# A change to a kernel

A Trainium2 kernel in raw Bass. Each change is traced through the code before it is run; then its result is given, and at the end why.

## The inputs

From the reference program:

~~~python
kernel_name = 'mk_adaln_ffn_d2_seqx_r4_dcc8e9'
~~~

The reference program's inputs, by name, type and shape:

~~~text
x: float32 [8, 256, 512]
cond_2048: float32 [8, 512]
L0_cond_W_ih: float32 [512, 1536]
L0_cond_W_hh: float32 [512, 1536]
L0_cond_b_ih: float32 [1536]
L0_cond_b_hh: float32 [1536]
L0_ffn_w_gate_router: float32 [8, 512]
L0_ffn_w_gate_proj: float32 [8, 192, 512]
L0_ffn_w_up_proj: float32 [8, 192, 512]
L0_ffn_w_down_proj: float32 [8, 512, 192]
L1_cond_W_emb: float32 [512, 1024]
L1_cond_b_emb: float32 [1024]
L1_cond_g_norm: float32 [512]
L1_cond_W_qkv: float32 [512, 1536]
L1_cond_g_q: float32 [32]
L1_cond_g_k: float32 [32]
L1_cond_W_out: float32 [512, 512]
L1_ffn_w1: float32 [1408, 512]
L1_ffn_w2: float32 [1408, 512]
L1_ffn_w3: float32 [512, 1408]
~~~

## The kernel

This version passes the check below. Parts that the changes do not touch are left out, as marked.

~~~python
from contextlib import ExitStack
import concourse.bass as bass
from concourse import mybir
F32 = mybir.dt.float32
F16 = mybir.dt.float16
U32 = mybir.dt.uint32
ACT = mybir.ActivationFunctionType
ALU = mybir.AluOpType
AX = mybir.AxisListType
P = 128
D = 512
KT = D // P
T = 256
B = 8
NTOK = T * B
CH = 512
NCH = NTOK // CH
TC = CH // B
# ... lines 19 to 23 left out
H = 16
DH = D // H
# ... lines 26 to 29 left out
SX = 16.0
SWX = SW * SX
# ... lines 32 to 35 left out
        self.arena, self.at = arena, start
# ... lines 37 to 52 left out
def gru_order():
    RZ, N, ALL = (0, 1), (2,), (0, 1, 2)
    def block(ks, js, gates):
        return [(k, j, gates) for j in js for k in ks]
# ... lines 57 to 59 left out
def mixed_net_kernel(nc, xT, condT, wih, whh, bias, wr, wgu, wdn, wemb, avec, gqk, wqkv, wout,
                     w1f, w2f, w3f, w1T, w2T, w3T, consts, out):
    with ExitStack() as ctx:
# ... lines 63 to 68 left out
        bank = [ctx.enter_context(nc.psum_tensor(f"bank{i}", [P, 512], F32)) for i in range(8)]
# ... lines 70 to 80 left out
        ss = sb("ss", [P, 2 * KT, B], F32)
        g16 = sb("g16", [P, KT], F32)
        gam = sb("gam", [P, 3], F32)
        gam2 = sb("gam2", [P, 3], F32)
        bhn = sb("bhn", [P, 2, 4, B], F16)
        bhf = sb("bhf", [P, 4, B], F32)
        cond = sb("cond", [P, KT, B], F32)
        gsum = sb("gsum", [P, NCH, 3], F32)
        thr = sb("thr", [P, 2, 3], F32)
        av = sb("av", [P, 3 * KT], F32)
        gq = sb("gq", [P, 2, DH], F32)
        gg = sb("gg", [P, DH], F32)
        ada = sb("ada", [P, 2, KT, B], F32)
# ... lines 94 to 97 left out
        hx = top.take([T, KT * B], F32)
# ... lines 99 to 102 left out
        girz = m.take([TC + 1, 2, 2 * KT * B], F16)
        gin = m.take([TC + 1, KT * B], F32)
# ... lines 105 to 110 left out
        mv = m.take([2, KT, 4, B], F16)
        H16 = m.take([KT * B], F32)
# ... lines 113 to 150 left out
        with nc.Block() as block:
            @block.sync
            def _(sp):
# ... lines 154 to 157 left out
                sp.dma_start(av[:, :], avec).then_inc(small_in, 16)
# ... lines 159 to 177 left out
            def _(pe):
# ... lines 179 to 193 left out
                def step(n1, n2, s, it):
# ... lines 195 to 199 left out
                    for k, j, gates in ORDER:
                        half, khalf = j // 2, k // 2
                        if gates != (2,) and (half, 0) not in opened:
                            opened.add((half, 0))
# ... lines 204 to 207 left out
                        if 2 in gates and (half, 1) not in opened:
                            opened.add((half, 1))
# ... lines 210 to 213 left out
                        if khalf not in seen:
                            seen.add(khalf)
                            pe.wait_ge(zh_ready[khalf], n1)
                            pe.wait_ge(u_ready[khalf], n1)
                        o = (j % 2) * B
                        for g in gates:
                            for part in range(2):
                                dst = PZ[half][:, :, g, o:o + B] if g < 2 else PN[half][:, :, o:o + B]
# ... lines 222 to 242 left out
            def _(act):
# ... lines 244 to 246 left out
                A.activation(id16[:, :], ident, ACT.Copy, scale=SX).then_inc(consts_done, 1)
                A.activation(sel.rearrange("p a b -> p (a b)"), cstage[:, :], ACT.Copy).then_inc(consts_done, 1)
                A.activation(H16[:, :], cond.rearrange("p a b -> p (a b)"), ACT.Copy, scale=SX).then_inc(h_init, 1)
                A.activation(mv[:, 1, :, 0, :], cond[:, :, :], ACT.Copy, scale=SX).then_inc(h_init, 1)
                for i in range(2 * KT):
# ... lines 252 to 255 left out
                    if i == KT - 1:
                        act.wait_ge(x_in, 16)
                        for k in range(KT):
                            A.activation(xs[:, 0, k, :], xc[:, k, :], ACT.Copy, scale=SX).then_inc(x_hi, 1)
# ... lines 260 to 269 left out
                def read_projections(c):
                    for mt in range(GM):
                        act.wait_ge(gi_mm, c * GM + mt + 1)
                        if mt < 8:
# ... lines 274 to 277 left out
                            A.activation(tmp[:, mt % 2, :], bank[4 + mt % 4][:, :], ACT.Identity,
                                         scale=1 / SX, bias=bgi[:, mt:mt + 1]).then_inc(gi_evac, 1)
                        else:
                            j = mt - 8
                            A.activation(gin[:, 0:TC, j * B:(j + 1) * B],
                                         bank[4 + mt % 4].rearrange("p (t b) -> p t b", b=B), ACT.Identity,
# ... lines 284 to 292 left out
                with act.Fori(0, NCH - 1) as c:
                    steps(c)
                    act.wait_ge(x_in, c * 16 + 32)
                    for k in range(KT):
                        A.activation(xs[:, 0, k, :], xc[:, k, :], ACT.Copy, scale=SX).then_inc(x_hi, 1)
# ... lines 298 to 300 left out
            def _(dve):
# ... lines 302 to 305 left out
                V.tensor_tensor(bgi[:, 0:8], bia[:, 0, 0:8], bia[:, 1, 0:8], ALU.add).then_inc(pads, 1)
                dve.wait_ge(pads, 1)
                V.tensor_scalar(bgi[:, 0:8], bgi[:, 0:8], SW, None, ALU.mult)
                V.tensor_scalar(bgi[:, 8:12], bia[:, 0, 8:12], SWX, None, ALU.mult)
                V.tensor_scalar(bhf[:, :, :], bia[:, 1, 8:12].unsqueeze(2).broadcast_to((P, 4, B)), SW, None,
                                ALU.mult).then_inc(pads, 1)
# ... lines 312 to 319 left out
                for i in range(2 * KT):
                    dve.wait_ge(w_hi, i + 1)
                    w = wihs if i < KT else whhs
                    V.scalar_tensor_tensor(w[:, 1, i % KT].rearrange("p a b -> p (a b)"), raw[:, i % 4, :], SW,
                                           w[:, 0, i % KT].rearrange("p a b -> p (a b)"), ALU.mult,
                                           ALU.subtract).then_inc(w_lo, 1)
                    if i == KT - 1:
                        for k in range(KT):
                            dve.wait_ge(x_hi, k + 1)
                            V.scalar_tensor_tensor(xs[:, 1, k, :], xc[:, k, :], SX, xs[:, 0, k, :], ALU.mult,
# ... lines 330 to 332 left out
                def step(n1, n2, s):
                    u_parts = [mv[:, s % 2, 2 * g:2 * g + 2] for g in range(2)]
                    def sum_rz(g):
# ... lines 336 to 338 left out
                        V.tensor_reduce(rzp[:, :, HALF[g]], PZ[g].rearrange("p a g c -> p g c a"), AX.X,
                                        ALU.add).then_inc(rz_pre[g], 1)
                    def times_r(g):
                        dve.wait_ge(rz_act[g], n1)
                        dve.wait_ge(n_mm[g], n1)
                        V.tensor_tensor(n5[:, HALF[g], 0:4], PN[g].rearrange("p a c -> p c a"),
                                        rz[:, 0, HALF[g]].unsqueeze(2).broadcast_to((P, 16, 4)),
                                        ALU.mult).then_inc(n_read[g], 1)
                    def one_minus_z(g):
                        V.tensor_scalar(om[:, HALF[g]], rz[:, 1, HALF[g]], -SX, SX, ALU.mult,
                                        ALU.add).then_inc(om_ready[g], 1)
                    def sum_n(g):
                        dve.wait_ge(n_read[g], n2)
                        V.tensor_reduce(npre[:, HALF[g]], n5[:, HALF[g]], AX.X, ALU.add).then_inc(n_pre[g], 1)
                    def form_u(g):
                        dve.wait_ge(n_act[g], n1)
                        V.tensor_tensor(uf[:, HALF[g]], nn[:, HALF[g]], om[:, HALF[g]], ALU.mult).then_inc(u_f32[g], 1)
                        V.tensor_tensor(u_parts[g][:, :, 2], halves(nn[:, HALF[g]]), halves(om[:, HALF[g]]),
                                        ALU.mult).then_inc(u_hi[g], 1)
# ... lines 358 to 373 left out
                def split_projections(c):
                    for mt in range(8):
                        g0, j = mt // 4, mt % 4
                        col = slice(g0 * 32 + j * B, g0 * 32 + (j + 1) * B)
                        src = tmp[:, mt % 2, :].rearrange("p (t b) -> p t b", b=B)
# ... lines 379 to 384 left out
                    V.tensor_reduce(gsum[:, c, :], wal[:, :, :], AX.X, ALU.add,
# ... lines 386 to 397 left out
                with dve.Fori(0, NCH - 1) as c:
                    steps(c)
                    for k in range(KT):
                        dve.wait_ge(x_hi, c * KT + KT + k + 1)
                        V.scalar_tensor_tensor(xs[:, 1, k, :], xc[:, k, :], SX, xs[:, 0, k, :], ALU.mult,
# ... lines 403 to 406 left out
            def _(pool):
# ... lines 408 to 417 left out
                def step(n1, n2, s, t):
                    for g in range(2):
# ... lines 420 to 423 left out
                        G.tensor_tensor(z_parts[:, :, 0], halves(rz[:, 1, HALF[g]]), halves(H16[:, HALF[g]]),
                                        ALU.mult).then_inc(zh_hi[g], 1)
                        G.tensor_tensor(zh[:, HALF[g]], rz[:, 1, HALF[g]], H16[:, HALF[g]],
                                        ALU.mult).then_inc(zh_f32[g], 1)
# ... lines 428 to 433 left out
                    G.tensor_tensor(H16[:, :], uf[:, :], zh[:, :], ALU.add).then_inc(h_new, 1)
# ... lines 435 to 482 left out
        ss_mm, gam_mm, prep = sem("ss_mm"), sem("gam_mm"), sem("prep")
# ... lines 484 to 496 left out
        def chunk_of_states(c, k):
            return hx[:, bass.ts(c, TC), k * B:(k + 1) * B]
        def tb(a):
            return a.rearrange("p (t b) -> p t b", b=B)
        with nc.Block() as block:
# ... lines 502 to 519 left out
            def _(pe):
# ... lines 521 to 531 left out
                def scale_and_shift():
                    pe.wait_ge(we_in, 16)
                    SS = bank[2][:, 0:2 * KT * B].rearrange("p (m b) -> p m b", b=B)
                    for mt in range(2 * KT):
                        for k in range(KT):
                            mm = nc.tensor.matmul(SS[:, mt, :], wel[:, k, mt * P:(mt + 1) * P], cond[:, k, :],
                                                  start=(k == 0), stop=(k == KT - 1))
                    mm.then_inc(ss_mm, 1)
                def chunk(c, first, last):
# ... lines 541 to 558 left out
                        for a in range(2):
                            n = 0
                            for w_, h_ in ((0, 0), (0, 1), (1, 0)):
                                for k in range(KT):
                                    mm = nc.tensor.matmul(bank[2 * a + mt % 2][:, :], wgus[:, w_, mt, a, k, :],
                                                          hc[:, h_, k, :], start=(n == 0), stop=(n == 3 * KT - 1))
                                    n += 1
                        mm.then_inc(gate_mm, 1)
                        if mt == 0:
                            pe.wait_ge(wp_done, c + 1)
                            WT = bank[7].bitcast(F16)[0:2 * E, 0:CH]
                            for st in range(4):
                                mm = nc.tensor.transpose(WT[:, st * P:(st + 1) * P], wp[:, st, :], id1[:, :])
                            mm.then_inc(wT_mm, 1)
                            pe.wait_ge(wT_done, c + 1)
                        pe.wait_ge(hf_done, c * FM + mt)
                        nc.tensor.matmul(bank[6][:, :], sel[:, mt, :], wT[:, :], start=True, stop=True)\
                            .then_inc(wb_mm, 1)
                    pe.wait_ge(hid_lo, c * FM + FM)
                    for j in range(KT):
                        if j < 2:
                            pe.wait_ge(down_out, c * KT + j)
                        else:
                            pe.wait_ge(down_out, c * KT + (j - 1))
                        n = 0
                        for mt in range(FM):
                            for w_, h_ in ((0, 0), (0, 1), (1, 0)):
                                mm = nc.tensor.matmul(bank[4 + j % 2][:, :], wdns[:, w_, mt, j * P:(j + 1) * P],
                                                      hid[:, h_, mt, :], start=(n == 0), stop=(n == 3 * FM - 1))
                                n += 1
                        mm.then_inc(down_mm, 1)
                        if last:
# ... lines 591 to 599 stand in the diff
                chunk(NCH - 1, False, True)
            @block.scalar
            def _(act):
                A = nc.scalar
                def split_states(c):
                    for k in range(KT):
                        A.activation(tb(hc[:, 0, k, :]), chunk_of_states(c, k), ACT.Copy).then_inc(hc_hi, 1)
                def split_weights(mt):
                    act.wait_ge(raw2_in[mt % 3], 32 * (mt // 3 + 1))
                    A.activation(wgus[:, 0, mt].rearrange("p a k f -> p (a k f)"), gul[:, mt % 3, :], ACT.Copy,
                                 scale=SW).then_inc(gu_hi, 1)
                    A.activation(wdns[:, 0, mt, :], dnl[:, mt % 3, :], ACT.Copy, scale=SW).then_inc(gu_hi, 1)
                def chunk(c, first, last):
                    act.wait_ge(top_dif, 2 * c + 2)
                    A.activation(pr[:, :, :], dif[:, :, :], ACT.Sigmoid, scale=1 / SWX).then_inc(probs, 1)
                    for mt in range(FM + 1):
                        if first and mt + 2 < FM:
                            split_weights(mt + 2)
                        if mt < FM:
                            act.wait_ge(gate_mm, c * FM + mt + 1)
                            A.activation(sg[:, mt % 2, :], bank[mt % 2][:, :], ACT.Sigmoid, scale=1 / SWX)\
                                .then_inc(sig_done, 1)
                        if mt == 0:
                            act.wait_ge(wT_mm, c + 1)
                            A.activation(wT[0:2 * E, :], bank[7].bitcast(F16)[0:2 * E, 0:CH], ACT.Copy)\
                                .then_inc(wT_done, 1)
                        if mt >= 1:
                            act.wait_ge(hf_done, c * FM + mt)
                            if mt == 1:
                                act.wait_ge(down_mm, c * KT)
                            A.activation(hid[:, 0, mt - 1, :], hf[:, (mt - 1) % 2, :], ACT.Copy).then_inc(hid_hi, 1)
                    if not last:
# ... lines 632 to 634 left out
                def squares(c, ks):
                    for k in ks:
# ... lines 637 to 668 left out
            def _(dve):
# ... lines 670 to 675 left out
                def split_weights(mt):
                    dve.wait_ge(gu_hi, 2 * mt + 1)
                    V.scalar_tensor_tensor(wgus[:, 1, mt].rearrange("p a k f -> p (a k f)"), gul[:, mt % 3, :], SW,
                                           wgus[:, 0, mt].rearrange("p a k f -> p (a k f)"), ALU.mult,
                                           ALU.subtract).then_inc(gu_lo, 1)
                    dve.wait_ge(gu_hi, 2 * mt + 2)
                    V.scalar_tensor_tensor(wdns[:, 1, mt, :], dnl[:, mt % 3, :], SW, wdns[:, 0, mt, :], ALU.mult,
                                           ALU.subtract).then_inc(gu_lo, 1)
                def route(c):
                    dve.wait_ge(score_mm, c + 1)
                    V.tensor_reduce(sc[:, :, :], bank[7][:, 0:64].rearrange("p (s a e) -> p s e a", s=4, a=2), AX.X,
                                    ALU.add).then_inc(scores, 1)
# ... lines 688 to 700 left out
                    for st in range(4):
                        V.tensor_scalar(w1st[:, st, :], iota, ixf[:, st, 0:1], pr[:, st, 0:1], ALU.is_equal,
                                        ALU.mult).then_inc(wts_a, 1)
                        V.tensor_scalar(w2nd[:, st, :], iota, ixf[:, st, 1:2], pr[:, st, 1:2], ALU.is_equal,
                                        ALU.mult).then_inc(wts_a, 1)
                    dve.wait_ge(wts_a, 8 * c + 8)
                    V.tensor_tensor(wgt[:, :, :], w1st[:, :, :], w2nd[:, :, :], ALU.add).then_inc(wts, 1)
# ... lines 708 to 711 left out
                def down(c, j):
                    dve.wait_ge(down_mm, c * KT + j + 1)
                    V.scalar_tensor_tensor(chunk_of_states(c, j), tb(bank[4 + j % 2][:, :]), 1 / SWX,
                                           tb(xr[:, j, :]), ALU.mult, ALU.add).then_inc(down_out, 1)
                def low_qkv(k):
                    dve.wait_ge(wq_hi, k + 1)
                    V.scalar_tensor_tensor(wqs[:, 1, k, :], wql[:, k, :], SW, wqs[:, 0, k, :], ALU.mult,
                                           ALU.subtract).then_inc(wq_lo, 1)
                def invert_x(c):
                    dve.wait_ge(rms_done, c + 1)
                    V.reciprocal(rinv[:, c * CH:(c + 1) * CH], rms[:, c % 2, :]).then_inc(rinv_done, 1)
                def prepare(j):
                    if j == 0:
                        low_qkv(0)
                        low_qkv(1)
                    if j == 1:
                        low_qkv(2)
                        low_qkv(3)
                        dve.wait_ge(wo_in, 16)
                        for k in range(KT):
                            V.tensor_tensor(wol[:, k, k * P:(k + 1) * P], wol[:, k, k * P:(k + 1) * P], ident,
                                            ALU.add).then_inc(wo_unit, 1)
                        dve.wait_ge(gam_mm, 1)
                        V.tensor_reduce(gam[:, :], bank[3][:, 0:3 * NCH].rearrange("p (c w) -> p w c", w=3), AX.X,
                                        ALU.add).then_inc(prep, 1)
                        dve.wait_ge(prep, 1)
                        V.tensor_scalar(gam2[:, :], gam[:, :], 1 / WN, 1e-8, ALU.mult, ALU.add).then_inc(prep, 1)
                        dve.wait_ge(prep, 2)
                        V.tensor_scalar(thr[:, 0, :], gam2[:, :], 0.5, None, ALU.mult)
                        V.tensor_scalar(thr[:, 1, :], gam2[:, :], -0.5, None, ALU.mult)
                        V.tensor_scalar(g16[:, :], av[:, 2 * KT:3 * KT], SX, None, ALU.mult)
                        V.tensor_tensor(gg[:, :], gq[:, 0, :], gq[:, 1, :], ALU.mult).then_inc(prep, 1)
                    if j == 2:
                        invert_x(0)
# ... lines 746 to 761 stand in the diff
                        if first and mt + 2 < FM:
                            split_weights(mt + 2)
                        if mt < FM:
                            dve.wait_ge(sig_done, c * FM + mt + 1)
                            V.scalar_tensor_tensor(ga[:, :], bank[mt % 2][:, :], 1 / SWX, sg[:, mt % 2, :], ALU.mult,
                                                   ALU.mult).then_inc(ga_done, 1)
                            dve.wait_ge(ga_done, c * FM + mt + 1)
                            V.scalar_tensor_tensor(gb[:, :], bank[2 + mt % 2][:, :], 1 / SW, ga[:, :], ALU.mult,
                                                   ALU.mult).then_inc(gb_done, 1)
                            dve.wait_ge(gb_done, c * FM + mt + 1)
                            dve.wait_ge(wb_mm, c * FM + mt + 1)
                            V.tensor_tensor(hf[:, mt % 2, :], bank[6][:, :], gb[:, :], ALU.mult).then_inc(hf_done, 1)
                        if mt >= 1:
                            dve.wait_ge(hid_hi, c * FM + mt)
                            V.tensor_tensor(hid[:, 1, mt - 1, :], hf[:, (mt - 1) % 2, :], hid[:, 0, mt - 1, :],
                                            ALU.subtract).then_inc(hid_lo, 1)
                    dve.wait_ge(xr_in, 16 * c + 16)
                    for j in range(KT):
                        if j == KT - 1 and not last:
                            split_states(c + 1)
                        if last:
# ... lines 783 to 790 stand in the diff
                                       ALU.subtract).then_inc(wr_done, 1)
                split_states(0)
                split_weights(0)
                split_weights(1)
                chunk(0, True, False)
                with dve.Fori(1, NCH - 1) as c:
                    chunk(c, False, False)
                chunk(NCH - 1, False, True)
            @block.gpsimd
            def _(pool):
                for c in range(NCH):
                    last = c == NCH - 1
                    pool.wait_ge(sqx_done, c * KT + (KT - 1 if last else KT))
                    nc.gpsimd.tensor_tensor(sqx[:, 0, :], sqx[:, 0, :], sqx[:, 1, :], ALU.add).then_inc(add_done, 1)
                    if not last:
                        nc.gpsimd.tensor_tensor(sqx[:, 2, :], sqx[:, 2, :], sqx[:, 3, :], ALU.add).then_inc(add_done, 1)
                    pool.wait_ge(add_done, 2 * c + (1 if last else 2))
                    nc.gpsimd.tensor_tensor(sqx[:, 0, :], sqx[:, 0, :], sqx[:, 2, :], ALU.add).then_inc(sumx_done, 1)
        S = T
        o2p = Mem(arena, ARENA - 4 * NTOK * KT).take([2, KT, NTOK], F16)
        m = Mem(arena, start_c)
        xnf = m.take([KT, S], F32)
        xn = m.take([2, KT, S], F16)
        qkr = m.take([4, D], F32)
        sqk = m.take([2, D], F32)
        ssk = m.take([4, H], F32)
        rmsk = m.take([4, H], F32)
        rk = m.take([4, H], F32)
        stk = m.take([4, H, 3 * DH], F16)
        qs = m.take([H, S], F16)
        ks = m.take([H, S], F16)
        vr = m.take([2, D], F32)
        vh = m.take([2, H, DH + 1], F16)
        vl = m.take([2, H, DH + 1], F16)
        mxs = m.take([2, H], F32)
# ... lines 826 to 830 left out
        of = m.take([2, H, DH], F32)
        oTp = m.take([2, KT, S], F16)
        KC = SX * SX
        SPLIT = (1, 0, 3, 2)
        PROJECT_AT = {0: 0, 1: 1, 2: 2, 3: 3, 5: 4, 7: 5}
# ... lines 836 to 841 left out
        vzero = sem("vzero")
# ... lines 843 to 857 left out
        def O_bank(q4):
            return bank[q4 % 2][:, 0:2 * 4 * (DH + 1)].rearrange("p (q h d) -> p q h d", q=2, h=4)
        with nc.Block() as block:
            @block.sync
            def _(sp):
# ... lines 863 to 868 left out
                with sp.Fori(0, B - 1) as b:
                    load_max(b + 1)
            @block.tensor
            def _(pe):
                def project(b, i, first=False):
                    if i == 0:
                        pe.wait_ge(xn_lo, b + 1)
                    if i < 2 and not first:
                        pe.wait_ge(o2_lo, 2 * b + i - 1)
                    elif i >= 2:
                        pe.wait_ge(qkv_out, 6 * b + i - 1)
                    half = i // 2 if i < 4 else i - 4
                    col = (i % 2 if i < 4 else 2) * D
                    n = 0
                    for w_, x_ in ((0, 0), (0, 1), (1, 0)):
                        for k in range(KT):
                            mm = nc.tensor.matmul(bank[5 + i % 2][:, :], xn[:, x_, k, half * P:(half + 1) * P],
                                                  wqs[:, w_, k, col:col + D], start=(n == 0), stop=(n == 3 * KT - 1))
                            n += 1
                    mm.then_inc(qkv_mm, 1)
# ... lines 889 to 901 left out
                def scores(b, h, first=False):
# ... lines 903 to 909 left out
                    for qt in range(2):
                        mm = nc.tensor.matmul(bank[4 + 3 * (h % 2)][:, qt * S:(qt + 1) * S],
                                              qs[0:96, h, qt * P:(qt + 1) * P], ks[0:96, h, :], start=True, stop=True)
                    mm.then_inc(s_mm, 1)
                def turn_max(b):
                    pe.wait_ge(max_done, H * b + H)
                    nc.tensor.transpose(bank[7][0:32, 0:P], mxs.rearrange("p q h -> p (q h)"), ident)\
                        .then_inc(mT_mm, 1)
                def scores_t(b, h, first=False):
# ... lines 919 to 924 left out
                    for kt in range(2):
                        mm = nc.tensor.matmul(bank[2 + h % 2][:, kt * S:(kt + 1) * S], ks[0:97, h, kt * P:(kt + 1) * P],
                                              qs[0:97, h, :], start=True, stop=True)
                    mm.then_inc(st_mm, 1)
                def values(b, h):
                    if h == 0:
                        pe.wait_ge(v_done, 2 * b + 2)
                    if h % 4 == 0:
                        pe.wait_ge(oTl_done, 4 * b + h // 4 + 1)
                    pe.wait_ge(pl_done, H * b + h + 1)
                    for qt in range(2):
                        n = 0
                        for kt in range(2):
                            for p_, v_ in ((ph, vh), (ph, vl), (pl, vh)):
                                mm = nc.tensor.matmul(O_bank(h // 4)[:, qt, h % 4, :],
                                                      p_[:, h % 3, kt, qt * P:(qt + 1) * P], v_[:, kt, h, :],
                                                      start=(n == 0), stop=(n == 5))
                                n += 1
                    mm.then_inc(av_head, 1)
                def turn_out(b, q4):
                    pe.wait_ge(o_done, 4 * b + q4 + 1)
                    for qt in range(2):
                        mm = nc.tensor.transpose(bank[q4 % 2][:, qt * P:(qt + 1) * P],
                                                 of[:, qt, 4 * q4:4 * q4 + 4, :].rearrange("p h d -> p (h d)"), ident)
                    mm.then_inc(oT_mm, 1)
                def project_out(b, jp, last):
                    if jp == 0:
                        pe.wait_ge(oTl_done, 4 * b + 6)
                    pe.wait_ge((qs_done, ks_done)[jp], 4 * b + (4 if last else 8))
                    for a in range(2):
                        j = 2 * jp + a
                        n = 0
                        for w_, x_ in ((0, 0), (0, 1), (1, 0)):
                            for k in range(KT):
                                mm = nc.tensor.matmul(bank[5 + jp][:, a * S:(a + 1) * S],
                                                      wos[:, w_, k, j * P:(j + 1) * P], oTp[:, x_, k, :],
                                                      start=(n == 0), stop=(n == 3 * KT - 1))
                                n += 1
# ... lines 963 to 974 stand in the diff
                            for i in MAX_AT.get(h, ()):
                                scores(b + 1, i)
                        values(b, h)
                    if not last:
                        scores(b + 1, 15)
                    turn_out(b, 3)
                    if not last:
                        turn_max(b + 1)
                    project_out(b, 0, last)
                    if not last:
                        scores_t(b + 1, 0)
                        scores_t(b + 1, 1)
                    project_out(b, 1, last)
                for i in range(6):
# ... lines 989 to 998 stand in the diff
                with pe.Fori(0, B - 1) as b:
                    batch(b, False)
                batch(B - 1, True)
            @block.scalar
            def _(act):
                A = nc.scalar
                def norm_x(b):
                    act.wait_ge(xnt_done, b + 1)
                    for k in range(KT):
                        A.activation(xnf[:, k, :], xnf[:, k, :], ACT.Identity, scale=ada[:, 0, k, bass.ds(b, 1)],
                                     bias=ada[:, 1, k, bass.ds(b, 1)]).then_inc(xnf_done, 1)
                    act.wait_ge(xnf_done, KT * b + KT)
                    A.activation(xn[:, 0], xnf[:, :, :], ACT.Copy).then_inc(xn_hi, 1)
                def take_out(b, i):
                    act.wait_ge(qkv_mm, 6 * b + i + 1)
                    A.activation(qkr[:, i, :] if i < 4 else vr[:, i - 4, :], bank[5 + i % 2][:, :], ACT.Copy,
                                 scale=1 / SWX if i < 4 else 1 / SW).then_inc(qkv_out, 1)
                def root(b):
                    act.wait_ge(ssk_done, 4 * b + 4)
                    A.activation(rmsk[:, :, :], ssk[:, :, :], ACT.Sqrt, scale=1 / DH, bias=epsb[:, :])\
                        .then_inc(rmsk_done, 1)
                def high_qk(b, n):
                    i = SPLIT[n]
                    if i % 2:
                        act.wait_ge(qk_unit, 4 * b + i + 1)
                    else:
                        act.wait_ge(q_gain, 2 * b + i // 2 + 1)
                    A.activation(stk[:, i, :, 0:DH], heads_of(qkr[:, i, :]), ACT.Copy).then_inc(qk_hi, 1)
                def stack(b, g):
                    act.wait_ge(ks_mm, 4 * b + g + 1)
                    A.activation(ks[0:96, 4 * g:4 * g + 4, :].rearrange("p h s -> p (h s)"),
                                 bank[6].bitcast(F16)[0:96, :], ACT.Copy).then_inc(ks_done, 1)
                def turn_max(b):
                    act.wait_ge(mT_mm, b + 1)
                    A.activation(mT[0:32, :], bank[7][0:32, 0:P], ACT.Copy, scale=-1 / KC).then_inc(mT_done, 1)
                def high_v(b):
                    for vt in range(2):
                        act.wait_ge(qkv_out, 6 * b + 5 + vt)
                        A.activation(vh[:, vt, :, 0:DH], heads_of(vr[:, vt, :]), ACT.Copy).then_inc(vh_done, 1)
                def softmax(b, h):
# ... lines 1039 to 1041 left out
                    A.activation(pf[:, h % 3, :], bank[2 + h % 2][:, :], ACT.Exp, scale=DH ** -0.5 / KC)\
                        .then_inc(exp_done, 1)
                    act.wait_ge(exp_done, H * b + h + 1)
                    if h >= 3:
                        act.wait_ge(av_head, H * b + h - 2)
                    A.activation(ph[:, h % 3].rearrange("p k s -> p (k s)"), pf[:, h % 3, :], ACT.Copy)\
                        .then_inc(ph_done, 1)
                def high_out(b, q4):
                    act.wait_ge(oT_mm, 4 * b + q4 + 1)
                    A.activation(oTp[:, 0, q4, :], bank[q4 % 2][:, 0:S], ACT.Copy).then_inc(oTh_done, 1)
                def batch(b, last, more):
                    softmax(b, 0)
                    for h in range(H):
                        if h + 1 < H:
                            softmax(b, h + 1)
                        if h % 4 == 1 and h > 4:
                            high_out(b, h // 4 - 1)
                        if not last:
                            if h in PROJECT_AT:
                                take_out(b + 1, PROJECT_AT[h])
                            if h == ROOT_AT:
                                root(b + 1)
                            for n in SPLIT_AT.get(h, ()):
                                high_qk(b + 1, n)
                            for g in STACK_AT.get(h, ()):
                                stack(b + 1, g)
                    high_out(b, 3)
                    if not last:
                        turn_max(b + 1)
                        high_v(b + 1)
                    if more:
                        norm_x(b + 2)
                    for jp in range(2):
                        act.wait_ge(wo_mm, 2 * b + jp + 1)
                        A.activation(o2p[:, 0, 2 * jp:2 * jp + 2, bass.ts(b, S)],
# ... lines 1077 to 1091 stand in the diff
                    batch(b, False, True)
                batch(B - 2, False, False)
                batch(B - 1, True, False)
            @block.vector
            def _(dve):
                V = nc.vector
                def norm_x(b):
                    x1 = hx.rearrange("p t (k b) -> p b k t", k=KT)[:, b]
                    r = rinv.rearrange("p (t b) -> p b t", b=B)[:, b].unsqueeze(1).broadcast_to((P, KT, S))
                    V.tensor_tensor(xnf[:, :, :], x1, r, ALU.mult).then_inc(xnt_done, 1)
                    dve.wait_ge(xn_hi, b + 1)
                    V.tensor_tensor(xn[:, 1], xnf[:, :, :], xn[:, 0], ALU.subtract).then_inc(xn_lo, 1)
                def sum_squares(b, i):
                    dve.wait_ge(sqk_done, 4 * b + i + 1)
                    V.tensor_reduce(ssk[:, i, :], heads_of(sqk[:, i % 2, :]), AX.X, ALU.add).then_inc(ssk_done, 1)
                def invert(b):
                    dve.wait_ge(rmsk_done, b + 1)
                    V.reciprocal(rk[:, :, :], rmsk[:, :, :]).then_inc(rk_done, 1)
                    dve.wait_ge(rk_done, b + 1)
                def normalise_qk(b, i):
                    V.scalar_tensor_tensor(heads_of(qkr[:, i, :]), heads_of(qkr[:, i, :]), SX,
                                           rk[:, i, :].unsqueeze(2).broadcast_to((P, H, DH)), ALU.mult,
                                           ALU.mult).then_inc(qk_unit, 1)
                def low_qk(b, n):
                    i = SPLIT[n]
                    lo, again = (1, 2) if i % 2 == 0 else (2, 1)
                    dve.wait_ge(qk_hi, 4 * b + n + 1)
                    V.tensor_copy(stk[:, i, :, again * DH:(again + 1) * DH], stk[:, i, :, 0:DH])
                    V.tensor_tensor(stk[:, i, :, lo * DH:(lo + 1) * DH], heads_of(qkr[:, i, :]), stk[:, i, :, 0:DH],
                                    ALU.subtract).then_inc(qk_lo, 1)
                def stack(b, g):
                    dve.wait_ge(qs_mm, 4 * b + g + 1)
                    V.tensor_copy(qs[0:96, 4 * g:4 * g + 4, :].rearrange("p h s -> p (h s)"),
                                  bank[5].bitcast(F16)[0:96, :]).then_inc(qs_done, 1)
                def maximum(b, h):
                    dve.wait_ge(s_mm, H * b + h + 1)
                    V.tensor_reduce(mxs[:, :, h], bank[4 + 3 * (h % 2)].rearrange("p (q s) -> p q s", q=2), AX.X,
                                    ALU.max).then_inc(max_done, 1)
                def low_v(b):
                    for vt in range(2):
                        dve.wait_ge(vh_done, 2 * b + vt + 1)
                        V.tensor_tensor(vl[:, vt, :, 0:DH], heads_of(vr[:, vt, :]), vh[:, vt, :, 0:DH],
# ... lines 1134 to 1138 left out
                def normalise(b, q4):
                    O = O_bank(q4)
                    dve.wait_ge(av_head, H * b + 4 * q4 + 4)
                    V.reciprocal(rc[:, :, :], O[:, :, :, DH]).then_inc(rc_done, 1)
                    dve.wait_ge(rc_done, 4 * b + q4 + 1)
                    V.tensor_tensor(of[:, :, 4 * q4:4 * q4 + 4, :], O[:, :, :, 0:DH],
                                    rc[:, :, :].unsqueeze(3).broadcast_to((P, 2, 4, DH)), ALU.mult).then_inc(o_done, 1)
# ... lines 1146 to 1149 left out
                def batch(b, last, more):
                    low_p(b, 0)
                    for h in range(H):
                        if h + 1 < H:
                            low_p(b, h + 1)
                        if h % 4 == 0 and h > 0:
                            normalise(b, h // 4 - 1)
                        if h % 4 == 1 and h > 4:
                            low_out(b, h // 4 - 1)
                        if not last:
                            if 0 < h < 5:
                                sum_squares(b + 1, h - 1)
                            if h == ROOT_AT:
                                invert(b + 1)
                            for i in NORM_AT.get(h, ()):
                                normalise_qk(b + 1, i)
                            for n in LOW_AT.get(h, ()):
                                low_qk(b + 1, n)
                            for g in STACK_AT.get(h, ()):
                                stack(b + 1, g)
                            for i in MAX_AT.get(h, ()):
                                maximum(b + 1, i)
                    normalise(b, 3)
                    if not last:
                        maximum(b + 1, 15)
                    low_out(b, 3)
                    if not last:
                        low_v(b + 1)
                    if more:
                        norm_x(b + 2)
                    for jp in range(2):
                        dve.wait_ge(o2_hi, 2 * b + jp + 1)
                        V.scalar_tensor_tensor(o2p[:, 1, 2 * jp:2 * jp + 2, bass.ts(b, S)],
# ... lines 1183 to 1192 stand in the diff
                for i in range(4):
                    sum_squares(0, i)
                invert(0)
                for i in range(4):
                    normalise_qk(0, i)
                for n in range(4):
                    low_qk(0, n)
                for g in range(4):
                    stack(0, g)
                for h in range(H):
                    maximum(0, h)
                low_v(0)
                norm_x(1)
                with dve.Fori(0, B - 2) as b:
                    batch(b, False, True)
                batch(B - 2, False, False)
                batch(B - 1, True, False)
            @block.gpsimd
            def _(pool):
                G = nc.gpsimd
                def batch(b):
                    for i in range(4):
                        pool.wait_ge(qkv_out, 6 * b + i + 1)
                        if i >= 2:
                            pool.wait_ge(ssk_done, 4 * b + i - 1)
                        G.tensor_tensor(sqk[:, i % 2, :], qkr[:, i, :], qkr[:, i, :], ALU.mult).then_inc(sqk_done, 1)
                    for i in (0, 2):
# ... lines 1220 to 1225 stand in the diff
        m = Mem(arena, base)
        w12 = m.take([HM, 2, KT, P], F16)
        w3q = m.take([HM, D], F16)
        tl = m.take([3, 3 * D], F32)
        neg = m.take([2, 3 * D], F16)
        sgd = m.take([2, CH], F32)
        hdf = m.take([2, CH], F32)
        hdp = m.take([2, HM, CH], F16)
        yo = m.take([2, CH], F32)
        t_in = [sem(f"t_in{i}") for i in range(3)]
        neg_done, q_done = sem("neg_done"), sem("q_done")
        up_mm, sgd_done, hdf_done, hdp_hi, hdp_lo = (sem("up_mm"), sem("sgd_done"), sem("hdf_done"), sem("hdp_hi"),
                                                     sem("hdp_lo"))
        y_mm, y_done, y_out = sem("y_mm"), sem("y_done"), two("y_out")
        with nc.Block() as block:
            @block.sync
            def _(sp):
                for mt in range(HM):
                    if mt >= 3:
                        sp.wait_ge(q_done, 3 * (mt - 2))
                    for i, w in enumerate((w1T, w2T)):
                        sp.dma_start(tl[:, mt % 3, i * D:(i + 1) * D], w[:, mt].rearrange("p k h -> p (k h)"))\
                            .then_inc(t_in[mt % 3], 16)
                    sp.dma_start(tl[:, mt % 3, 2 * D:3 * D], w3T[:, mt, :]).then_inc(t_in[mt % 3], 16)
                with sp.Fori(0, NCH) as c:
                    for j in range(KT):
                        sp.wait_ge(y_done, c * KT + j + 1)
                        sp.dma_start(out[:, j, bass.ts(c, CH)], yo[:, j % 2, :]).then_inc(y_out[j % 2], 16)
                sp.wait_ge(y_out[0], 8 * KT * NCH)
                sp.wait_ge(y_out[1], 8 * KT * NCH)
            @block.gpsimd
            def _(pool):
# ... lines 1258 to 1300 left out
            def _(act):
                A = nc.scalar
                def chunk(c, first):
                    for mt in range(HM + 1):
                        if mt < HM:
                            act.wait_ge(up_mm, c * HM + mt + 1)
                            A.activation(sgd[:, mt % 2, :], bank[mt % 2][:, :], ACT.Sigmoid, scale=1 / SX)\
# ... lines 1308 to 1317 left out
            def _(dve):
# ... lines 1319 to 1326 left out
                def chunk(c, first):
                    for mt in range(HM + 1):
                        if first and mt + 2 < HM:
                            quantise(mt + 2)
                        if mt < HM:
                            dve.wait_ge(hdp_lo, c * HM + (mt - 1 if mt >= 2 else 0))
                            dve.wait_ge(sgd_done, c * HM + mt + 1)
                            V.scalar_tensor_tensor(hdf[:, mt % 2, :], bank[2 + mt % 2][:, :], 1 / SX,
                                                   sgd[:, mt % 2, :], ALU.mult, ALU.mult).then_inc(hdf_done, 1)
# ... lines 1336 to 1339 left out
                    for j in range(KT):
# ... lines 1341 to 1344 left out
                        V.tensor_tensor(yo[:, j % 2, :].rearrange("p (b t) -> p b t", b=2),
                                        bank[4 + j % 2].rearrange("p (b t) -> p b t", b=2), x1,
                                        ALU.add).then_inc(y_done, 1)
# ... lines 1348 to 1354 left out
def kernel(**inputs):
# ... lines 1356 to 1382 left out
    c[:, 128:256] = np.kron(np.eye(P // DH), np.ones((DH, DH)))
# ... lines 1384 to 1398 left out
    return np.ascontiguousarray(got.reshape(P, KT, B, T).transpose(2, 3, 1, 0).reshape(B, T, D))
~~~

## The check

Each version is built for the chip and then run in the instruction-level simulator with its race detector on. The run must end, and the outputs must be finite and agree with the reference within bounds. A version can fail by a data race, a semaphore race, a deadlock, NaN or inf, wrong values, a read of memory that it has not written, or a refusal by the build. The simulator fills memory that was never written with NaN and refuses most reads of bytes that still belong to an earlier tile.

## Change 1, to the kernel above

~~~diff
--- before.py
+++ after.py
@@ -591,9 +591,9 @@
                             if j == 0:
                                 nc.tensor.matmul(bank[3][:, 0:3 * NCH], ones[:, :], gsum.rearrange("p c w -> p (c w)"),
                                                  start=True, stop=True).then_inc(gam_mm, 1)
-                            if j == 1:
-                                scale_and_shift()
                             sum_x(j)
+                    if last:
+                        scale_and_shift()
                 chunk(0, True, False)
                 with pe.Fori(1, NCH - 1) as c:
                     chunk(c, False, False)
@@ -746,16 +746,9 @@
                         dve.wait_ge(wq_hi, KT + 1)
                         V.scalar_tensor_tensor(wos[:, 1], wol[:, :, :], SW, wos[:, 0], ALU.mult,
                                                ALU.subtract).then_inc(wq_lo, 1)
-                        dve.wait_ge(ss_mm, 1)
-                        V.tensor_tensor(ss[:, :, :], bank[2][:, 0:2 * KT * B].rearrange("p (m b) -> p m b", b=B),
-                                        av[:, 0:2 * KT].unsqueeze(2).broadcast_to((P, 2 * KT, B)),
-                                        ALU.add).then_inc(prep, 1)
-                        dve.wait_ge(prep, 4)
-                        V.scalar_tensor_tensor(ada[:, 0], ss[:, 0:KT, :], 1.0,
-                                               g16[:, :].unsqueeze(2).broadcast_to((P, KT, B)), ALU.add, ALU.mult)
-                        V.tensor_scalar(ada[:, 1], ss[:, KT:2 * KT, :], SX, None, ALU.mult).then_inc(prep, 1)
                     if j == 3:
                         invert_x(1)
+                        invert_x(2)
                 def chunk(c, first, last):
                     route(c)
                     for mt in range(FM + 1):
@@ -783,8 +776,15 @@
                             prepare(j)
                         down(c, j)
                     if last:
-                        invert_x(2)
                         invert_x(3)
+                        dve.wait_ge(ss_mm, 1)
+                        V.tensor_tensor(ss[:, :, :], bank[2][:, 0:2 * KT * B].rearrange("p (m b) -> p m b", b=B),
+                                        av[:, 0:2 * KT].unsqueeze(2).broadcast_to((P, 2 * KT, B)),
+                                        ALU.add).then_inc(prep, 1)
+                        dve.wait_ge(prep, 4)
+                        V.scalar_tensor_tensor(ada[:, 0], ss[:, 0:KT, :], 1.0,
+                                               g16[:, :].unsqueeze(2).broadcast_to((P, KT, B)), ALU.add, ALU.mult)
+                        V.tensor_scalar(ada[:, 1], ss[:, KT:2 * KT, :], SX, None, ALU.mult).then_inc(prep, 1)
                 V.memset(wT[:, :], 0.0).then_inc(wT_zero, 1)
                 dve.wait_ge(wr_done, 1)
                 V.scalar_tensor_tensor(wrs[:, :, 1, :], wrf[:, :, :], SW, wrs[:, :, 0, :], ALU.mult,
@@ -963,12 +963,14 @@
                     mm.then_inc(wo_mm, 1)
                 def batch(b, last):
                     for h in range(H):
+                        if h == 0 and not last:
+                            project(b + 1, 0)
                         if h + 2 < H:
                             scores_t(b, h + 2)
                         if h % 4 == 1 and h > 4:
                             turn_out(b, h // 4 - 1)
                         if not last:
-                            if h in PROJECT_AT:
+                            if h > 0 and h in PROJECT_AT:
                                 project(b + 1, PROJECT_AT[h])
                             for g in STACK_AT.get(h, ()):
                                 stack(b + 1, g)
@@ -989,10 +991,9 @@
                     project(0, i, True)
                 for g in range(4):
                     stack(0, g)
-                pe.wait_ge(vzero, 1)
                 for h in range(H):
                     scores(0, h, True)
-                pe.wait_ge(vzero, 4)
+                pe.wait_ge(vzero, 3)
                 turn_max(0)
                 scores_t(0, 0, True)
                 scores_t(0, 1, True)
@@ -1077,15 +1078,16 @@
                                      bank[5 + jp].rearrange("p (a s) -> p a s", a=2), ACT.Copy,
                                      scale=1 / SW).then_inc(o2_hi, 1)
                 norm_x(0)
-                for i in range(6):
+                for i in range(4):
                     take_out(0, i)
                 root(0)
+                take_out(0, 4)
+                take_out(0, 5)
                 for n in range(4):
                     high_qk(0, n)
                 for g in range(4):
                     stack(0, g)
                 turn_max(0)
-                act.wait_ge(vzero, 4)
                 high_v(0)
                 norm_x(1)
                 with act.Fori(0, B - 2) as b:
@@ -1183,10 +1185,6 @@
                                                bank[5 + jp].rearrange("p (a s) -> p a s", a=2), 1 / SW,
                                                o2p[:, 0, 2 * jp:2 * jp + 2, bass.ts(b, S)], ALU.mult,
                                                ALU.subtract).then_inc(o2_lo, 1)
-                V.memset(ks[96:97, :, :], KC).then_inc(vzero, 1)
-                V.memset(mxs[:, :, :], 0.0).then_inc(vzero, 1)
-                V.memset(vh[:, :, :, DH:DH + 1], 1.0).then_inc(vzero, 1)
-                V.memset(vl[:, :, :, DH:DH + 1], 0.0).then_inc(vzero, 1)
                 V.memset(rk[:, :, :], 0.0).then_inc(o2_lo, 2)
                 V.memset(rc[:, :, :], 0.0).then_inc(oTl_done, 2)
                 norm_x(0)
@@ -1220,6 +1218,12 @@
                         pool.wait_ge(qk_unit, 4 * b + i + 1)
                         G.tensor_tensor(heads_of(qkr[:, i, :]), heads_of(qkr[:, i, :]),
                                         gg[:, :].unsqueeze(1).broadcast_to((P, H, DH)), ALU.mult).then_inc(q_gain, 1)
+                nc.gpsimd.memset(vh[:, :, :, DH:DH + 1], 1.0).then_inc(vzero, 1)
+                pool.wait_ge(vzero, 1)
+                nc.gpsimd.memset(vl[:, :, :, DH:DH + 1], 0.0).then_inc(vzero, 1)
+                pool.wait_ge(vzero, 2)
+                nc.gpsimd.memset(ks[96:97, :, :], KC).then_inc(vzero, 1)
+                pool.wait_ge(vzero, 3)
                 batch(0)
                 with pool.Fori(0, B - 1) as b:
                     batch(b + 1)
~~~

### Trace

**1. The diff, hunk by hunk.**
- PE, last FFN chunk: `scale_and_shift()` (bank[2], `wel`, `cond`, `ss_mm`) moves from j == 1 to after the j loop.
- DVE `prepare`: the `ss`/`ada` block leaves j == 2; `invert_x(2)` enters j == 3.
- DVE chunk tail: `invert_x(3)`, then the `ss`/`ada` block (`ss_mm`, `prep`, bank[2]).
- PE attention `batch`: `project(b + 1, 0)` (bank[5], `xn_lo`, `o2_lo`) goes ahead of `scores_t(b, 2)`.
- PE prologue: the wait `vzero` 1 goes; `vzero` 4 becomes 3.
- ACT prologue: `take_out(0, 4)` and `take_out(0, 5)` go after `root(0)`; the wait `vzero` 4 goes.
- DVE prologue: four memsets go (ks row 96, mxs, and the last columns of vh and vl).
- Pool prologue: three memsets (vh, vl, ks) with waits on `vzero` between them.

**2. bank[2] at the new place.** Earlier readers of bank[2] are DVE's `gb` instructions, `bank[2 + mt % 2]`. PE has passed `pe.wait_ge(hid_lo, c * FM + FM)` before any down matmul, and `hid_lo` follows hf and gb for every mt, so those reads are over. Down uses banks 4 and 5; the gam matmul uses bank 3. The body of `sum_x` is left out, so its banks are not visible. The matmuls run later on the same queue, and TensorE matmuls complete in program order per the Trainium skill's TensorE page. Each `SS[:, mt, :]` group opens with start at k == 0 and closes before the next opens, so clearing the bank's bits harms no open group.

**3. The DVE consumer.** `dve.wait_ge(ss_mm, 1)` still stands before the read of bank[2]. `prep` runs: gam 1, gam2 2, gg 3 (all in `prepare(1)`), ss 4, ada 5. `dve.wait_ge(prep, 4)` can only be met by the ss add, as before. `g16` is written in `prepare(1)`, ahead of the gg increment, and read after `prep` 4. `av` is still a loaded sb tensor. `ada` is first read by ACT's `norm_x` in the next `nc.Block()`. Is its write now too late? `invert_x(3)` previously stood last in this block, with its result `rinv` read by the next block's `norm_x`; the ada writes sit in the same block and the same queue position class. Their ordering rests on the block boundary, just as that of the hx and rinv data does.

**4. Can the moved pair block?** PE after j == 3 runs `sum_x(3)`, which needs chunk 3's squares, hence `down(3, 3)`. DVE reaches its `ss_mm` wait only after `down(3, 3)` and `invert_x(3)`. Neither waits on something the other holds behind it: `invert_x(3)` needs `rms_done` 4, from `sum_x(3)`, which precedes `scale_and_shift`.

**5. `invert_x(2)` before `down(c, 3)`.** Now DVE waits `rms_done` >= 3 before it issues `down(3, 3)`. Is there a cycle? PE's `sum_x(2)` is issued in trip j == 2, after the down matmuls of j == 2, which needed `down_out` 12 + 1 = 13. It needs chunk 2's squares and Pool's sums: Pool trip c = 2 waits `sqx_done` 12. PE trip j == 3 waits `down_out` 14, given by `down(3, 1)`, already issued.
The remaining link is ACT: its root of chunk 2 must not stand behind squares of chunk 3, k = 3, which need `down_out` 16. Those ACT lines are left out. The printed helper `squares(c, ks)` takes a subset of k, and Pool's last trip waits for `c * KT + (KT - 1)`, three squares, so the last one is handled separately; this leaves room for the root ahead of it, without proving it. No cycle appears in printed lines.
As to reuse of `rms[:, c % 2, :]`, each inversion keeps its order 0, 1, 2, 3, and `rinv_done` counts keep their meaning.

**6. `project(b + 1, 0)` first.** Its waits are `xn_lo` b + 2 and `o2_lo` 2b + 1. First trip, b = 0: `xn_lo` 2 comes from the prologue's `norm_x(1)`; `o2_lo` stands at 2 from the rk memset. Middle trip, b = 3: `xn_lo` 5 comes from `norm_x(4)` at the end of batch 2; `o2_lo` 7 is 2 + 4 + 1, the jp = 0 read of batch 2. Last use, b = 6: `xn_lo` 8 from `norm_x(7)` in batch 5, `o2_lo` 13 = 2 + 10 + 1. None needs `scores_t(b, 2)`.
bank[5] was read by ACT (`o2_hi`) and then DVE (`o2_lo`), so the write is ordered after both. For b = 0 the last reader of bank[5] is DVE's `stack(0, 3)`; scores over heads 12 to 15 need its qs data, and `turn_max(0)` needs `max_done` 16, which DVE raises after its stacks. The guard `h > 0` prevents a second project at h == 0, so `qkv_mm` counts hold.

**7. ACT's reordered take_outs.** `root(0)` waits `ssk_done` 4; that needs `sqk_done` 4; Pool needs `qkv_out` 4, which `take_out(0, 0..3)` supplies. PE's `project(0, 4)` waits `qkv_out` 3 and `project(0, 5)` waits 4, both met. So no hang. Banks 5 and 6 are next overwritten by PE's `stack(0, g)`, whose waits are left out. That stack consumes `stk` produced by `high_qk`, which still follows both take_outs on ACT's strict FIFO queue, as in the former order.

**8. Removed memset of mxs.** Does `turn_max` read unwritten columns? It reads [P, 32]; `maximum(0, h)` writes `mxs[:, :, h]` for h = 0..15, two columns each, all 32, and PE waits `max_done` 16. Nothing is left unwritten.

**9. Memsets on Pool.** All three targets are in SBUF, which GpSimd may write; row 96 begins a quadrant. `vzero` goes 1, 2, 3, each separated by a wait, and PE waits 3, which only all three can meet. The first reader of ks row 96 is `scores_t(0, 0)`, after that wait; vh and vl column DH are first read in `values(0, 0)`, later still. `scores(0, h)` reads only `ks[0:96]`, so the dropped `vzero` 1 guarded nothing there.
Pool's memsets have no wait on others, so `batch(0)` follows freely. Any `vzero` wait in the left-out SP lines is not visible.

**10. ACT without its wait.** `high_v(0)` writes `vh[:, vt, :, 0:DH]`, and Pool writes column 32. Bytes per head: 0 to 63 against 64 to 65, disjoint; likewise vl in `low_v`. Would interleaved strides be taken as overlap? The GRU code has DVE writing `u_parts[g][:, :, 2]` and Pool writing `z_parts[:, :, 0]`, interleaved slices of what appears to be the same mv layout, so element-wise separation is consistent with passing code. By bytes no conflict exists.

**11. Weighing.** No printed line yields a fault. The riskiest new wait is `invert_x(2)` ahead of `down(3, 3)`, which would hang if ACT's unseen root of chunk 2 stood behind the last square; PE's `sum_x(2)` in trip j == 2 makes it satisfiable. The riskiest access is vh/vl/ks from Pool, closed by `pe.wait_ge(vzero, 3)`. The forecast is that the version passes, with a hang as the leading alternative.

Verdict before the run: it passes the check (chance of passing: 77 in 100).

### Result

The version passed the check.

## Why change 1 passed

A near version failed with a data race:

~~~text
RaceCondition: Serialization hazard (Pool instruction with Q7 core 6 writing SBUF partitions 96-111 then Pool instruction with Q7 core 0 writing SBUF partitions 96-111): the earlier instruction is Pool instruction #2085 and engine Pool is only synchronized with Pool instructions through #2083 when the current instruction issues; two Q7 cores both reading, or both writing, the same 16 SBUF partitions at the same time can corrupt data and hang the Pool engine (seen on trn2 hardware). Make the Pool engine wait for the earlier instruction's completion before it issues the current one.
Earlier instruction:
[cut]
~~~

From that version to this one:

~~~diff
--- before.py
+++ after.py
@@ -964,4 +964,6 @@
                 def batch(b, last):
                     for h in range(H):
+                        if h == 0 and not last:
+                            project(b + 1, 0)
                         if h + 2 < H:
                             scores_t(b, h + 2)
@@ -969,5 +971,5 @@
                             turn_out(b, h // 4 - 1)
                         if not last:
-                            if h in PROJECT_AT:
+                            if h > 0 and h in PROJECT_AT:
                                 project(b + 1, PROJECT_AT[h])
                             for g in STACK_AT.get(h, ()):
@@ -1218,6 +1220,9 @@
                                         gg[:, :].unsqueeze(1).broadcast_to((P, H, DH)), ALU.mult).then_inc(q_gain, 1)
                 nc.gpsimd.memset(vh[:, :, :, DH:DH + 1], 1.0).then_inc(vzero, 1)
+                pool.wait_ge(vzero, 1)
                 nc.gpsimd.memset(vl[:, :, :, DH:DH + 1], 0.0).then_inc(vzero, 1)
+                pool.wait_ge(vzero, 2)
                 nc.gpsimd.memset(ks[96:97, :, :], KC).then_inc(vzero, 1)
+                pool.wait_ge(vzero, 3)
                 batch(0)
                 with pool.Fori(0, B - 1) as b:
~~~

The easiest place to break was the start of Pool's stream, where three memsets now stand: vh and vl on all 128 partitions, then `ks[96:97, :, :]` on one. In a Pool compute instruction the Q7 cores are counted from the operand's start partition. For vh and vl, partitions 96-111 therefore belong to core 6; for the ks memset, which starts at 96, partition 96 belongs to core 0.

The near version issued the three memsets with no wait between them. Its message names core 6 and then core 0, both writing partitions 96-111, with Pool synchronized only through #2083 while the earlier instruction is #2085. The likely pair is the vl memset and the ks memset; the message's operand lines are cut.

Here `pool.wait_ge(vzero, 2)` stands directly before the ks memset, and only the vh and vl increments can bring `vzero` to 2. `pool.wait_ge(vzero, 3)` likewise separates ks from the full-height work of `batch(0)`. The rule comes from the message. The GPSIMD page supports its base: consecutive Pool instructions are no barrier between Q7 cores.

The other differing lines, the moved `project(b + 1, 0)`, do not bear on this message.

On a chip. No chip run of this version is shown, and a pass in the simulator leaves that open.

The trace in hindsight. The forecast was right. Step 9 holds the deciding lines, since it notes each memset is "separated by a wait", but it gives no reason for them: it never says that core 6 and core 0 both write partitions 96-111. Its false words are "so `batch(0)` follows freely": Pool first meets `pool.wait_ge(vzero, 3)`, then `qkv_out` 1 for its first multiply. Step 11 credits `pe.wait_ge(vzero, 3)` with closing the memsets; that orders PE's reads, while Pool's own waits at 2 and 3 close the core hazard. Step 5 left open ACT's unseen root order; the pass settles that it does not hang. Steps 2, 5, 7 and 9 rested partly on left-out lines, and step 10 on an inferred layout.

To carry over. When memsets move to Pool, count the Q7 cores of each from its start partition, and require a wait on the earlier one's completion wherever neighbouring Pool instructions put different cores on the same 16 partitions.
